# A change to a kernel

A Trainium2 kernel in raw Bass. Each change is traced through the code before it is run; then its result is given, and at the end why.

## The inputs

From the reference program:

~~~python
kernel_name = 'mk_xattn_ffn_d2_seqx_r4_b0ce83'
~~~

The reference program's inputs, by name, type and shape:

~~~text
x: float32 [16, 128, 256]
ctx_768: float32 [16, 128, 192]
L0_xattn_ln1_g: float32 [256]
L0_xattn_ln1_b: float32 [256]
L0_xattn_ln2_g: float32 [192]
L0_xattn_ln2_b: float32 [192]
L0_xattn_Wq: float32 [256, 256]
L0_xattn_bq: float32 [256]
L0_xattn_Wk: float32 [192, 256]
L0_xattn_bk: float32 [256]
L0_xattn_Wv: float32 [192, 256]
L0_xattn_bv: float32 [256]
L0_xattn_Wo: float32 [256, 256]
L0_xattn_bo: float32 [256]
L0_ffn_slot_init: float32 [64, 256]
L0_ffn_slot_scale: float32 [64, 1]
L0_ffn_w1: float32 [128, 512]
L0_ffn_b1: float32 [128]
L0_ffn_w2: float32 [64, 128]
L0_ffn_b2: float32 [64]
L0_ffn_gru_wih: float32 [768, 256]
L0_ffn_gru_whh: float32 [768, 256]
L0_ffn_gru_bih: float32 [768]
L0_ffn_gru_bhh: float32 [768]
L0_ffn_wv: float32 [256, 256]
L0_ffn_bv: float32 [256]
L0_ffn_wo: float32 [256, 256]
L0_ffn_bo: float32 [256]
L0_ffn_tau: float32 [1]
L1_xattn_Wq: float32 [256, 256]
L1_xattn_bq: float32 [256]
L1_xattn_Wk: float32 [192, 256]
L1_xattn_bk: float32 [256]
L1_xattn_Wv: float32 [192, 256]
L1_xattn_bv: float32 [256]
L1_xattn_W1: float32 [256, 512]
L1_xattn_b1: float32 [512]
L1_xattn_W2: float32 [512, 256]
L1_xattn_b2: float32 [256]
L1_ffn_gate_w: float32 [8, 256]
L1_ffn_w13_weight: float32 [8, 1024, 256]
L1_ffn_w2_weight: float32 [8, 256, 512]
~~~

## The kernel

This version passes the check below. Parts that the changes do not touch are left out, as marked.

~~~python
from contextlib import ExitStack
import numpy as np
import concourse.bass as bass
from concourse import mybir
F32 = mybir.dt.float32
ALU = mybir.AluOpType
ACT = mybir.ActivationFunctionType
AXX = mybir.AxisListType.X
P = 128
B, S, D = 16, 128, 256
DC = 192
KD = D // P
GB = 4
GT = GB * S
NG = B // GB
NSLOT, TOPK = 64, 8
NH, HD = 16, 16
HT8 = P // HD
# ... lines 19 to 25 stand in the diff
def columns(parts):
    at, out = 0, {}
    for name, n in parts:
        out[name] = (at, n)
        at += n
    return out, at
# ... lines 32 to 41 stand in the diff
    ("WqT", KD * D), ("WkT", KD * D), ("Wq", KD * D), ("Wo", KD * D), ("WvT", KD * D), ("Wv", KD * D),
    ("whh", KD * 3 * D), ("fwv", KD * D), ("fwoT", KD * D), ("slots", KD * NSLOT),
])
# ... lines 45 to 51 stand in the diff
        def sem(name):
            return stack.enter_context(nc.semaphore(name))
        ps = stack.enter_context(nc.psum_tensor("ps", [P, 8, 512], F32))
        EXP_N = KD * 2 * INTER + INTER // P * D
        experts = sb("experts", [P, NE * EXP_N])
        carve_at = [NE // 2 * EXP_N]
        def carve(n):
            at = carve_at[0]
            carve_at[0] += n
            assert carve_at[0] <= NE * EXP_N
            return experts[:, at:at + n]
        keep = sb("keep", [P, KEEP_N])
        rows = sb("rows", [P, ROWS_N])
        ring = sb("ring", [P, 6 * 1024])
        def kept(name, t=1):
            at, n = KEEP[name]
            v = keep[:, at:at + n]
            return v.rearrange("p (t n) -> p t n", t=t) if t > 1 else v
        def fold(name, t=KD):
            at, n = FOLD[name]
            return ring[:, at:at + n].rearrange("p (t n) -> p t n", t=t)
        def row(name):
            at, n = ROWS[name]
            return rows[:, at:at + n]
        assert FOLD_N <= 6 * 1024
        ident, ones = kept("ident"), kept("ones")
# ... lines 78 to 97 left out
        spare_hf = sb("HF", [P, H1 // P * GT])
# ... lines 99 to 101 left out
        HF, OT, xT0 = split(spare_hf[:, :], H1 // P), split(spare_ot[:, :], KD), split(XT0, KD)
# ... lines 103 to 114 left out
        KB = [split(ring[:, 1024 * n:1024 * n + 1024], HT8) for n in range(2)]
        PP = [split(ring[:, 1024 * n:1024 * n + 1024], HT8) for n in range(2, 4)]
        PQ = [split(ring[:, 1024 * n:1024 * n + 1024], HT8) for n in range(4, 6)]
# ... lines 118 to 121 left out
        minus_half = sb("minus_half", [P, GB])
        mark = sb("mark", [P, 1])
        nm = sb("nm", [P, GB])
        sm = sb("sm", [P, GB])
        m8 = sb("m8", [P, GB, 8])
# ... lines 127 to 150 stand in the diff
        at += 2 * ROW
        XIT = [keep[:, at + D * n:at + D * n + D].rearrange("p (k n) -> p k n", k=KD) for n in range(2)]
        at += 2 * D
        HA = [keep[:, at + INTER * n:at + INTER * n + INTER] for n in range(2)]
        HAT = [keep[:, at + INTER * n:at + INTER * n + INTER].rearrange("p (k n) -> p k n", k=INTER // P) for n in range(2, 4)]
        YO = [spare_ot[:, D * n:D * n + D] for n in range(2)]
        keep_in, fold_in, rows_in = sem("keep_in"), sem("fold_in"), sem("rows_in")
        keep_in2 = sem("keep_in2")
        x_in, c_in, y_in, stored = (sem(t) for t in ("x_in", "c_in", "y_in", "stored"))
        names = ("xh ch ch_pad xT_ps xT cT_ps cT q_ps q v_ps v s_ps nm p pT_ps pT o_ps "
                 "xh2 xT2_ps xT2 h_ps h lg_ps top ex al aT_ps aT si_ps gi gx_ps rz rz_act n_pre n_act sn sv_ps sv fo_ps x2 "
                 "xh3 xb xT3_ps xT3 k_ps k v1_ps v1 q1_ps q1 f_ps f y_ps xh4 xT4_ps xT4 gl_ps gl "
                 "kb sc_ps sub exp pt_ps pt ot_ps ot")
        names += "".join(f" var_{m} rs_{m}" for m in norms)
# ... lines 165 to 184 stand in the diff
                step(2 * m + 1, 1, m)
                step(2 * m + 2, 0, m + 1)
        def bank(k):
            return ps[:, k, :]
        def attend_bank(u):
            return 7 if u < UNITS - 1 else 3
        def halves(k):
            return ps[:, k:k + 2, :].rearrange("p t (h n) -> p (t h) n", h=2)
        block = stack.enter_context(nc.Block())
        @block.sync
        def _(sp):
            def rows_of(m, first=False):
                if not first:
                    sp.wait_ge(s["x2"], m)
                sp.dma_start(X0, x_g[m]).then_inc(x_in, 16)
                sp.dma_start(C, c_g[m]).then_inc(c_in, 16)
            def context_of(m, first=False):
                if not first:
                    sp.wait_ge(s["v1_ps"], m)
                sp.dma_start(YT, ctxT_d[m]).then_inc(y_in, 16)
            def store(n):
                sp.wait_ge(s["xh4"], n + 1)
                sp.dma_start(x3_g[n], X4[:, :, :]).then_inc(stored, 16)
                sp.dma_start(xh_g[n], XH4[:, :, :]).then_inc(stored, 16)
            rows_of(0, first=True)
            sp.dma_start(keep[:, 0:KEEP_A], keep_d[:, 0:KEEP_A]).then_inc(keep_in, 16)
            sp.dma_start(ring[:, 0:FOLD_N], fold_d).then_inc(fold_in, 16)
            sp.dma_start(rows[:, :], rows_d.partition_broadcast(P)).then_inc(rows_in, 16)
            sp.dma_start(keep[:, KEEP_A:KEEP_N], keep_d[:, KEEP_A:KEEP_N]).then_inc(keep_in2, 16)
            context_of(0, first=True)
            for n in range(NE // 2):
                sp.dma_start(experts[:, n * EXP_N:(n + 1) * EXP_N], experts_d[n]).then_inc(early_in[n], 16)
            with sp.Fori(0, LAST) as n:
                rows_of(n + 1)
                context_of(n + 1)
                store(n)
            sp.wait_ge(s["x2"], NG)
            for n in range(NE // 2):
                if n == NE // 2 - 1:
# ... lines 224 to 240 stand in the diff
        @block.gpsimd
        def _(pool):
            def root(n, name):
                pool.wait_ge(s["var_" + name], n + 1)
                pool.tensor_tensor(var[name][:, :], var[name][:, :], minus_half[:, :], ALU.pow).then_inc(s["rs_" + name], 1)
# ... lines 246 to 249 left out
            def spread_keys(n, u):
# ... lines 251 to 255 left out
                pool.tensor_tensor(KB[u % 2], KT[:, t, bb * S:(bb + 1) * S].unsqueeze(1).broadcast_to([P, HT8, S]),
                                   kept("head_mask").unsqueeze(2).broadcast_to([P, HT8, S]), ALU.mult).then_inc(s["kb"], 1)
            def add_bias(n):
                pool.wait_ge(s["xh3"], n + 1)
                pool.tensor_tensor(X1[:, :, :], X1[:, :, :],
                                   row("ab2").unsqueeze(1).broadcast_to([P, GB, D]), ALU.add).then_inc(s["xb"], 1)
            pool.memset(minus_half[:, :], -0.5).then_inc(half_set, 1)
            pool.wait_ge(half_set, 1)
# ... lines 264 to 272 stand in the diff
            with pool.Fori(0, LAST) as n:
                spread_keys(n, 0)
                roots_in(n + 1)
                for u in range(1, 6):
                    spread_keys(n, u)
# ... lines 278 to 280 left out
                add_bias(n)
                root(n, "xh4")
                root(n + 1, "xh3")
            for u in range(UNITS):
# ... lines 285 to 310 stand in the diff
                act.wait_ge(s["xT_ps"], m + 1)
                act.copy(xT0, ps[:, 0:2, :]).then_inc(s["xT"], 1)
            def context_turned(m):
                act.wait_ge(s["cT_ps"], m + 1)
                act.copy(CT[:, 0, :], bank(2))
                act.copy(CT[:, 1, :], bank(7)).then_inc(s["cT"], 1)
            def query(m):
                act.wait_ge(s["q_ps"], m + 1)
                for t in range(KD):
                    ins = act.activation(Q[:, t, :], bank(1 + t), ACT.Identity, bias=q_col[:, t:t + 1], scale=kept("ln2_g")[:, t:t + 1])
                ins.then_inc(s["q"], 1)
            def exp_scores(m):
                act.wait_ge(s["nm"], m + 1)
                for t in range(GB):
                    ins = act.activation(PR[:, t, :], bank(2)[:, t * S:(t + 1) * S], ACT.Exp, bias=nm[:, t:t + 1],
# ... lines 326 to 342 left out
            def shares_turned(m):
                act.wait_ge(s["aT_ps"], m + 1)
                for o in range(2):
                    ins = act.activation(AT[:, :, o, :], bank(0)[:, 0:2 * P].rearrange("p (h n) -> p h n", h=2),
                                         ACT.Copy, scale=kept("half_mask")[:, o:o + 1])
# ... lines 348 to 351 left out
            def candidate(m):
                act.wait_ge(s["n_pre"], m + 1)
                for t in range(KD):
                    ins = act.activation(NN[:, t, :], NN[:, t, :], ACT.Tanh, bias=kept("bih")[:, 4 + t:5 + t], scale=1.0)
                ins.then_inc(s["n_act"], 1)
            def key(n):
                act.wait_ge(s["k_ps"], n + 1)
                for k in range(KD):
                    ins = act.activation(KT[:, k, :], bank(5 + k), ACT.Identity, bias=kept("abk")[:, k:k + 1], scale=1.0)
                ins.then_inc(s["k"], 1)
            def rows3_turned(n):
                act.wait_ge(s["xT3_ps"], n + 1)
                act.copy(xT1[:, :, :], ps[:, 3:5, :]).then_inc(s["xT3"], 1)
            def query1(n):
                act.wait_ge(s["q1_ps"], n + 1)
                for t in range(KD):
                    ins = act.activation(Q1[:, t, :], bank(3 + t), ACT.Identity, bias=kept("abq")[:, t:t + 1], scale=1.0)
# ... lines 369 to 372 left out
            def probs1_turned(n, u):
# ... lines 374 to 376 left out
                act.copy(PQ[u % 2], ps[:, 5:7, :].rearrange("p t (h n) -> p (t h) n", h=4)).then_inc(s["pt"], 1)
            def hidden1(n):
                for m in range(H1 // P):
                    act.wait_ge(s["f_ps"], H1 // P * n + m + 1)
                    ins = act.activation(HF[:, m, :], bank(3 + m), ACT.Relu, bias=kept("ab1")[:, m:m + 1], scale=1.0)
                ins.then_inc(s["f"], 1)
            def rows4_turned(n):
                act.wait_ge(s["xT4_ps"], n + 1)
                act.copy(xT1[:, :, :], ps[:, 3:5, :]).then_inc(s["xT4"], 1)
# ... lines 386 to 394 stand in the diff
            probs_turned(0)
            act.wait_ge(keep_in2, 16)
            key(0)
            rows2_turned(0)
            hidden(0)
            exp_logits(0)
# ... lines 401 to 407 stand in the diff
                rows_turned(n + 1)
                context_turned(n + 1)
                exp1(n, 0)
                query(n + 1)
# ... lines 412 to 441 left out
            act.sem_inc(turns, 1)
            act.sem_inc(y_ok, 2)
            act.wait_ge(g_diff, 1)
            act.activation(prob, prob, ACT.Exp).then_inc(g_exp, 1)
            def turned(t, u):
                act.wait_ge(xt_ps, t + 1)
                act.copy(XIT[u], XT_PS.rearrange("p (k n) -> p k n", k=KD)).then_inc(xt, 1)
            def gate(t, u):
                act.wait_ge(gu_ps, t + 1)
                act.activation(HA[u], ps[:, 2 * u, :], ACT.Silu).then_inc(silu, 1)
# ... lines 452 to 455 left out
            def step(t, u, half):
                turned(t + 2, u)
                gate(t + 1, 1 - u)
                answer(t - 1, 1 - u)
# ... lines 460 to 464 left out
            tiles_of(act, step)
            gate(NT - 1, 0)
            for t in range(NT - 3, NT):
                answer(t, t % 2)
        @block.tensor
        def _(pe):
# ... lines 471 to 476 left out
            def turn_rows(src, banks):
                for k, o in enumerate(banks):
                    for t in range(GB):
                        ins = turn(bank(o)[:, t * S:(t + 1) * S], src[:, t, k * P:(k + 1) * P])
# ... lines 481 to 494 left out
            def value(m):
                pe.wait_ge(s["q"], m + 1)
                for t in range(GB):
                    ins = mm(halves(0)[:, t, :], [(CT[:, k, t * S:(t + 1) * S], vo[:, k, :]) for k in range(KD)])
                ins.then_inc(s["v_ps"], 1)
            def score(m):
                pe.wait_ge(s["q"], m + 1)
                for t in range(GB):
                    tok = slice(t * S, (t + 1) * S)
                    ins = mm(bank(2)[:, tok], [(Q[:, k, tok], CT[:, k, tok]) for k in range(KD)])
                ins.then_inc(s["s_ps"], 1)
            def turn_probs(m):
                pe.wait_ge(s["p"], m + 1)
                for t in range(GB):
                    ins = turn(bank(2)[:, t * S:(t + 1) * S], PR[:, t, :])
# ... lines 510 to 522 left out
            def logits(m):
                pe.wait_ge(s["h"], m + 1)
                for t in range(GB):
                    ins = mm(bank(2)[:, t * NSLOT:(t + 1) * NSLOT], [(HT[:, t * S:(t + 1) * S], kept("w2"))])
                ins.then_inc(s["lg_ps"], 1)
            def slot_inputs(m):
# ... lines 529 to 532 left out
                for k in range(KD):
                    for t in range(GB):
                        at = (k * GB + t) * NSLOT
                        mm(bank(1)[:, at:at + NSLOT], [(XH0[:, t, k * P:(k + 1) * P], AL[:, t, :])])
                mm(bank(2)[:, 0:GB * NSLOT], [(ones, AL.rearrange("p t n -> p (t n)"))]).then_inc(s["si_ps"], 1)
            def gates(m):
                pe.wait_ge(s["aT"], m + 1)
                pe.wait_ge(s["gi"], m + 1)
                for g, o in enumerate((0, 2, 1)):
                    for h in range(KD):
                        at = (g * KD + h) * P
                        ins = mm(bank(o)[:, h * 256:(h + 1) * 256], [(kept("wih", KD)[:, k, at:at + P], GI[:, k, :]) for k in range(KD)])
# ... lines 545 to 583 left out
            def turn_probs1(n, u):
# ... lines 585 to 589 left out
                for h in range(HT8):
                    ins = turn(ps[:, 5 + h // 4, h % 4 * S:(h % 4 + 1) * S], PP[u % 2][:, h, :])
                ins.then_inc(s["pt_ps"], 1)
            def attend1(n, u):
# ... lines 594 to 597 left out
                for st in range(4):
                    out = ps[32 * st:32 * st + 32, attend_bank(u), :]
                    mm(out[:, 0:S], [(V1[:, bb, o, 32 * (4 * t + st):32 * (4 * t + st) + 32], PQ[u % 2][:, 2 * st + o, :]) for o in range(2)])
                    ins = mm(out[:, S:2 * S], [(kept("ones_half", 2)[:, o, :], PQ[u % 2][:, 2 * st + o, :]) for o in range(2)])
                ins.then_inc(s["ot_ps"], 1)
            def hidden1(n):
                pe.wait_ge(s["ot"], UNITS * (n + 1))
                for m in range(H1 // P):
                    mm(bank(3 + m), [(kept("aW1", KD)[:, k, m * P:(m + 1) * P], OT[:, k, :]) for k in range(KD)]).then_inc(s["f_ps"], 1)
            def outputs1(n, half):
                if not half:
                    pe.wait_ge(s["f"], n + 1)
                for t in (2 * half, 2 * half + 1):
                    ins = mm(halves(3)[:, t, :], [(HF[:, k, t * S:(t + 1) * S], kept("aW2", H1 // P)[:, k, :]) for k in range(H1 // P)])
                if half:
# ... lines 613 to 616 left out
            def gate_logits(n):
                pe.wait_ge(s["xT4"], n + 1)
                for t in range(GB):
                    ins = mm(bank(7)[:, t * NE:(t + 1) * NE], [(xT1[:, k, t * S:(t + 1) * S], kept("gate", KD)[:, k, :]) for k in range(KD)])
                ins.then_inc(s["gl_ps"], 1)
            w1 = kept("w1", 4)
            pe.wait_ge(keep_in, 16)
# ... lines 624 to 627 left out
            for m in range(KD):
                mm(ps[:, 3, m * D:(m + 1) * D], [(WqT[:, k, m * P:(m + 1) * P], WkT[:, k, :]) for k in range(KD)])
                mm(ps[:, 4, m * D:(m + 1) * D], [(WvT[:, k, m * P:(m + 1) * P], Wo[:, k, :]) for k in range(KD)])
                mm(ps[:, 5, m:m + 1], [(Wq[:, k, m * P:(m + 1) * P], kept("ln1_b")[:, k:k + 1]) for k in range(KD)])
                mm(ps[:, 5, 2 + m:3 + m], [(Wv[:, k, m * P:(m + 1) * P], kept("ln2_b")[:, k:k + 1]) for k in range(KD)])
                ins = mm(ps[:, 6, m * D:(m + 1) * D], [(fold("fwv")[:, k, m * P:(m + 1) * P], fold("fwoT")[:, k, :]) for k in range(KD)])
# ... lines 634 to 636 left out
            for m in range(KD):
                mm(ps[:, 7, m:m + 1], [(WkT[:, k, m * P:(m + 1) * P], u_col[:, k:k + 1]) for k in range(KD)])
            mm(ps[:, 3, 0:D], [(spread[:, k, :], Wo[:, k, :]) for k in range(KD)]).then_inc(fold_ps, 1)
            query(0)
            pe.wait_ge(keep_in2, 16)
            mm(ps[:, 6, 0:1], [(w1[:, 2 + k, :], slot_mean[:, k:k + 1]) for k in range(KD)])
            mm(ps[:, 5, 0:D], [(spread[:, 2 + k, :], fold("fwoT")[:, k, :]) for k in range(KD)]).then_inc(fold_ps, 1)
            value(0)
            score(0)
            for m in range(6):
                ins = mm(ps[:, 4, m * NSLOT:(m + 1) * NSLOT], [(fold("whh")[:, k, m * P:(m + 1) * P], slots[:, k, :]) for k in range(KD)])
# ... lines 648 to 660 left out
            with pe.Fori(0, LAST) as n:
# ... lines 662 to 719 left out
            outputs1(LAST, 0)
            outputs1(LAST, 1)
            turn_x4(LAST)
            gate_logits(LAST)
            pe.wait_ge(picks, 1)
# ... lines 725 to 730 stand in the diff
            pe.wait_ge(routed, 1)
            def turn_in(t, u, half):
                pe.wait_ge(xi_in[u], 16 * (half + 1))
                if not isinstance(t, int) or t:
                    pe.wait_ge(xt, t)
                for k in range(KD):
                    ins = turn(XT_PS[:, k * P:(k + 1) * P], XI[u][:, k * P:(k + 1) * P])
                ins.then_inc(xt_ps, 1)
            def gate_up(t, u):
                at = pe.value_load(e_id[0:1, bass.ds(t, 1)], min_val=0, max_val=NE - 1) * EXP_N
                pe.wait_ge(xt, t + 1)
                for g in range(2):
                    for k in range(KD):
                        ins = pe.matmul(ps[:, 2 * u + g, :], XIT[u][:, k, :], experts[:, bass.ds(at + (2 * k + g) * INTER, INTER)],
                                        start=(k == 0), stop=(k == KD - 1))
                ins.then_inc(gu_ps, 1)
            def turn_act(t, u):
                pe.wait_ge(act_ok, t + 1)
                for k in range(INTER // P):
                    ins = turn(ps[:, 7, k * P:(k + 1) * P], HA[u][:, k * P:(k + 1) * P])
                ins.then_inc(ha_ps, 1)
            def down(t, u):
                at = pe.value_load(e_id[0:1, bass.ds(t, 1)], min_val=0, max_val=NE - 1) * EXP_N
                pe.wait_ge(y_ok, t + 1)
                pe.wait_ge(ha, t + 1)
                for k in range(INTER // P):
                    ins = pe.matmul(Y_PS[u], HAT[u][:, k, :], experts[:, bass.ds(at + 2 * KD * INTER + k * D, D)],
                                    start=(k == 0), stop=(k == INTER // P - 1))
                ins.then_inc(y_ps, 1)
            def step(t, u, half):
                turn_in(t + 2, u, half + 1)
                gate_up(t + 1, 1 - u)
                down(t - 1, 1 - u)
                turn_act(t, u)
# ... lines 765 to 770 left out
            tiles_of(pe, step)
            gate_up(NT - 1, 0)
            down(NT - 3, 0)
            turn_act(NT - 2, 1)
            down(NT - 2, 1)
            turn_act(NT - 1, 0)
            down(NT - 1, 0)
        @block.vector
        def _(dve):
            settle = dve.drain
            def spread_of(src, width, name, scale=1.0, eps=EPS):
# ... lines 782 to 787 left out
                dve.tensor_scalar(var[name][:, :], mv[name][:, :, 1], scale, eps, ALU.mult, ALU.add).then_inc(s["var_" + name], 1)
            def norm(n, src, out, width, name):
                dve.wait_ge(s["rs_" + name], n + 1)
                for t in range(GB):
                    ins = dve.tensor_scalar(out[:, t, 0:width], src[:, t, 0:width], mv[name][:, t, 0:1], var[name][:, t:t + 1],
                                            ALU.subtract, ALU.mult)
# ... lines 794 to 801 left out
            def value(m):
                dve.wait_ge(s["v_ps"], m + 1)
                dve.tensor_tensor(V, halves(0), vo_row[:, :].unsqueeze(1).broadcast_to([P, GB, D]), ALU.add).then_inc(s["v"], 1)
            def most(m):
# ... lines 806 to 808 left out
                dve.tensor_scalar(nm[:, :], nm[:, :], -float(D) ** -0.5, None, ALU.mult).then_inc(s["nm"], 1)
# ... lines 810 to 813 left out
            def add_attention(m):
                dve.wait_ge(s["o_ps"], m + 1)
                for t in range(GB):
                    dve.scalar_tensor_tensor(X0[:, t, :], halves(0)[:, t, :], sm[:, t:t + 1], X0[:, t, :], ALU.mult, ALU.add)
            def top(m):
                dve.wait_ge(s["lg_ps"], m + 1)
                dve.tensor_tensor(LG, split(bank(2)[:, 0:GB * NSLOT], GB), row("b2").unsqueeze(1).broadcast_to([P, GB, NSLOT]), ALU.add)
# ... lines 821 to 826 left out
                dve.tensor_scalar(nm[:, :], m8[:, :, 0], inv_tau[:, 0:1], -1.0, ALU.mult, ALU.mult).then_inc(s["top"], 1)
                settle()
                dve.tensor_tensor(MK, LK, LG, ALU.is_lt)
            def shares(m):
                settle()
                dve.wait_ge(s["ex"], m + 1)
                dve.tensor_tensor(EX, EX, MK, ALU.mult)
# ... lines 834 to 838 left out
                dve.tensor_tensor(AL, EX, sm[:, :].unsqueeze(2).broadcast_to([P, GB, NSLOT]), ALU.mult).then_inc(s["al"], 1)
            def slot_inputs(m):
# ... lines 841 to 845 left out
                dve.tensor_tensor(GI, split(bank(1), KD), RW.unsqueeze(1).broadcast_to([P, KD, 256]), ALU.mult).then_inc(s["gi"], 1)
            def per_batch(v):
                return v.rearrange("p (t n) -> p t n", t=GB)
            def for_batches(v):
                return v.unsqueeze(1).broadcast_to([P, GB, NSLOT])
# ... lines 851 to 857 left out
            def candidate(m):
                dve.wait_ge(s["rz_act"], m + 1)
                for k in range(KD):
                    dve.tensor_tensor(per_batch(NN[:, k, :]), per_batch(RZ[:, 0, k * 256:(k + 1) * 256]), for_batches(gh[:, 4 + k, :]), ALU.mult)
                settle()
                dve.tensor_tensor(NN, NN, split(bank(1), KD), ALU.add).then_inc(s["n_pre"], 1)
            def new_slots(m):
                dve.wait_ge(s["n_act"], m + 1)
                for k in range(KD):
                    dve.tensor_tensor(per_batch(DF[:, k, :]), for_batches(slots[:, k, :]), per_batch(NN[:, k, :]), ALU.subtract)
# ... lines 868 to 871 left out
            def slot_values(m):
                dve.wait_ge(s["sv_ps"], m + 1)
                dve.tensor_tensor(SV, split(bank(0), 2), fvo_row[:, :].unsqueeze(1).broadcast_to([P, 2, D]), ALU.add).then_inc(s["sv"], 1)
# ... lines 875 to 877 left out
            def value1(n):
                dve.wait_ge(s["v1_ps"], n + 1)
                dve.wait_ge(v1_zero, 1)
                for t in range(GB):
                    for o in range(2):
                        half = lambda v: v.rearrange("p (h n) -> p h n", n=32)[:, :, o * HD:(o + 1) * HD]
                        ins = dve.tensor_tensor(half(V1[:, t, o, :]), half(halves(5)[:, t, :]), half(row("abv")), ALU.add)
                ins.then_inc(s["v1"], 1)
            def shift(n, u, at=3):
# ... lines 887 to 892 left out
                dve.tensor_tensor(PP[u % 2], sc, mx[u % 2][:, :].unsqueeze(2).broadcast_to([P, HT8, S]), ALU.subtract).then_inc(s["sub"], 1)
            def divide(n, u):
# ... lines 895 to 899 left out
                dve.tensor_tensor(OT[:, t, bb * S:(bb + 1) * S], bank(o)[:, 0:S], rc[u % 2][:, :], ALU.mult).then_inc(s["ot"], 1)
            def add_outputs(n):
                dve.wait_ge(s["xb"], n + 1)
                dve.wait_ge(stored, 32 * (n + 1))
                dve.wait_ge(s["y_ps"], n + 1)
                dve.tensor_tensor(X4[:, :, :], X1[:, :, :], halves(3), ALU.add)
            def gate_logits(n):
                dve.wait_ge(s["gl_ps"], n + 1)
                dve.tensor_copy(gl[:, bass.ds(n * GB, GB), :], split(bank(7)[:, 0:GB * NE], GB)).then_inc(s["gl"], 1)
# ... lines 909 to 911 left out
            dve.wait_ge(keep_in, 16)
            dve.tensor_tensor(slots[:, :, :], fold("slots"), row("slot_scale").unsqueeze(1).broadcast_to([P, KD, NSLOT]), ALU.mult)
            dve.tensor_scalar(inv_tau[:, :], row("tau"), -1.0, None, ALU.mult)
            dve.tensor_copy(b_rz[:, :], kept("bhh"))
# ... lines 916 to 922 left out
            dve.tensor_tensor(b_rz[:, 0:4], b_rz[:, 0:4], kept("bih")[:, 0:4], ALU.add)
# ... lines 924 to 926 left out
            for m in range(KD):
                dve.tensor_scalar(qk[:, m, :], ps[:, 3, m * D:(m + 1) * D], kept("ln1_g")[:, m:m + 1], None, ALU.mult)
                dve.tensor_scalar(vo[:, m, :], ps[:, 4, m * D:(m + 1) * D], kept("ln2_g")[:, m:m + 1], None, ALU.mult)
            dve.tensor_copy(fvo[:, :, :], split(ps[:, 6, :], KD))
            dve.tensor_tensor(u_col[:, :], ps[:, 5, 0:KD], kept("bq"), ALU.add)
            dve.tensor_tensor(w_col[:, :], ps[:, 5, 2:2 + KD], kept("bv"), ALU.add)
            settle()
            for k in range(KD):
                dve.tensor_scalar(spread[:, k, :], ones, w_col[:, k:k + 1], None, ALU.mult)
                dve.tensor_scalar(spread[:, 2 + k, :], ones, kept("fbv")[:, k:k + 1], None, ALU.mult)
            settle()
            dve.tensor_copy(mark[:, :], w_col[:, 0:1]).then_inc(fold_ok, 1)
            dve.wait_ge(fold_ps, 2)
            dve.tensor_tensor(q_col[:, :], ps[:, 7, 0:KD], kept("ln2_g"), ALU.mult)
            dve.tensor_tensor(vo_row[:, :], ps[:, 3, 0:D], row("bo"), ALU.add)
            settle()
            dve.tensor_copy(mark[:, :], w_col[:, 0:1]).then_inc(fold_ok, 1)
# ... lines 944 to 946 left out
            dve.tensor_tensor(b1_col[:, :], ps[:, 6, 0:1], kept("b1"), ALU.add)
            dve.tensor_tensor(fvo_row[:, :], ps[:, 5, 0:D], row("fbo"), ALU.add)
            dve.tensor_tensor(gh[:, :, :], ps[:, 4, 0:6 * NSLOT].rearrange("p (m n) -> p m n", m=6),
                              b_rz[:, :].unsqueeze(2).broadcast_to([P, 6, NSLOT]), ALU.add)
            settle()
            dve.tensor_copy(mark[:, :], w_col[:, 0:1]).then_inc(fold_ok, 1)
# ... lines 953 to 969 left out
            with dve.Fori(0, LAST) as n:
# ... lines 971 to 1023 left out
            def over(v, n):
                return v.unsqueeze(2).broadcast_to([P, B, n])
            def ranks(v, n, before, out):
                one, two_ = (t[:, 0:B * n * n].rearrange("p (b e o) -> p b e o", b=B, e=n) for t in (cmp1, cmp2))
                other, own = v.unsqueeze(2).broadcast_to([P, B, n, n]), v.unsqueeze(3).broadcast_to([P, B, n, n])
                dve.tensor_tensor(one, other, own, ALU.is_gt)
                dve.tensor_tensor(two_, other, own, ALU.is_equal)
                settle()
                dve.tensor_tensor(two_, two_, kept(before, n).unsqueeze(1).broadcast_to([P, B, n, n]), ALU.mult)
# ... lines 1033 to 1039 left out
            dve.tensor_tensor(prob, gl[:, :, :], over(g_max, NE), ALU.subtract).then_inc(g_diff, 1)
            dve.wait_ge(g_exp, 1)
            dve.tensor_reduce(g_max, prob, AXX, ALU.add)
# ... lines 1043 to 1045 left out
            dve.tensor_tensor(prob, prob, over(g_max, NE), ALU.mult)
            settle()
            in_groups = lambda v: v.rearrange("p b (g e) -> p b g e", g=NGRP)
            dve.tensor_reduce(g_top, in_groups(prob), AXX, ALU.max)
            settle()
            ranks(g_top, NGRP, "before_group", r4)
            dve.tensor_scalar(g_ok, r4, float(NPICK), None, ALU.is_lt)
            settle()
            dve.tensor_tensor(in_groups(masked), in_groups(prob), g_ok.unsqueeze(3).broadcast_to([P, B, NGRP, NE // NGRP]), ALU.mult)
            settle()
            ranks(masked, NE, "before_expert", work)
            dve.tensor_scalar(picked, work, float(NPICK), None, ALU.is_lt).then_inc(picks, 1)
            dve.tensor_scalar(first, work, 0.0, None, ALU.is_equal)
            dve.tensor_scalar(second, work, 1.0, None, ALU.is_equal)
            settle()
            dve.tensor_tensor(prob, masked, picked, ALU.mult)
            settle()
            dve.tensor_reduce(w_sum, prob, AXX, ALU.add)
# ... lines 1064 to 1072 stand in the diff
            here, there, step = total, sums, 1
            while step < B:
                dve.tensor_copy(there[:, 0:step, :], here[:, 0:step, :])
                dve.tensor_tensor(there[:, step:B, :], here[:, step:B, :], here[:, 0:B - step, :], ALU.add)
                settle()
                here, there, step = there, (sums2 if there is sums else sums), 2 * step
            c816 = cmp1[:, 0:NE * B].rearrange("p (e t) -> p e t", e=NE)
            dve.tensor_tensor(c816, here[:, B - 1, :].unsqueeze(2).broadcast_to([P, NE, B]),
                              kept("tile_start").unsqueeze(1).broadcast_to([P, NE, B]), ALU.is_gt)
# ... lines 1082 to 1085 left out
            dve.tensor_tensor(c88, kept("before_expert", NE), n_tiles.unsqueeze(1).broadcast_to([P, NE, NE]), ALU.mult)
# ... lines 1087 to 1090 left out
            dve.tensor_scalar(t_off, t_off, float(P), None, ALU.mult)
            settle()
            ct8 = cmp1[:, 0:NT * NE].rearrange("p (t e) -> p t e", t=NT)
            dve.tensor_tensor(ct8, t_end.unsqueeze(1).broadcast_to([P, NT, NE]), kept("tile_no").unsqueeze(2).broadcast_to([P, NT, NE]), ALU.is_le)
            dve.tensor_tensor(place, here, total, ALU.subtract)
            settle()
            dve.tensor_reduce(e_flt, ct8, AXX, ALU.add)
            dve.tensor_tensor(place, place, ps[:, 0, 0:B * NE].rearrange("p (b e) -> p b e", b=B), ALU.add)
            settle()
            dve.tensor_scalar(e_id[:, :], e_flt, float(NE - 1), None, ALU.min)
            dve.tensor_scalar(e_min, e_flt, float(NE - 1), None, ALU.min)
            dve.tensor_tensor(place, place, t_off.unsqueeze(1).broadcast_to([P, B, NE]), ALU.add)
            settle()
            for k, which in enumerate((first, second)):
                dve.tensor_tensor(work, place, which, ALU.mult)
# ... lines 1106 to 1119 stand in the diff
                dve.wait_ge(silu, t + 1)
                dve.wait_ge(picked_ok, t + 1)
                dve.scalar_tensor_tensor(HA[u], HA[u], row_w[u][:, 0:1], ps[:, 2 * u + 1, :], ALU.mult, ALU.mult).then_inc(act_ok, 1)
            def turned(t, u):
                dve.wait_ge(ha_ps, t + 1)
# ... lines 1125 to 1131 stand in the diff
                turned(t, u)
                number(t - 1, 1 - u)
            pick(0, 0, 0)
            pick(1, 1, 0)
            gated(0, 0)
# ... lines 1137 to 1139 left out
            tiles_of(dve, step)
            gated(NT - 1, 0)
            for t in range(NT - 3, NT):
                if t > NT - 3:
                    turned(t, t % 2)
                number(t, t % 2)
def packed(parts, width, arrays):
    out = np.zeros((P, width), np.float32)
    for name, (at, n) in parts.items():
        out[:, at:at + n] = np.reshape(arrays[name], (P, n))
    return out
def tiles(w):
    k = -(-w.shape[0] // P)
    full = np.zeros((k * P, w.shape[1]), w.dtype)
    full[:w.shape[0]] = w
    return full.reshape(k, P, w.shape[1]).transpose(1, 0, 2)
def wide(w, n):
    full = np.zeros((w.shape[0], n), w.dtype)
    full[:, :w.shape[1]] = w
    return full
def kernel(**inputs):
    import concourse.bacc as bacc
    from concourse.bass_utils import run_bass_kernel_spmd
    v = {k: np.asarray(a) for k, a in inputs.items()}
    A, Fn, L, M = (lambda n: v["L0_xattn_" + n]), (lambda n: v["L0_ffn_" + n]), (lambda n: v["L1_xattn_" + n]), (lambda n: v["L1_ffn_" + n])
    col = lambda w: tiles(w.reshape(-1, 1))[:, :, 0]
    half = np.zeros((P, 2, 32), np.float32)
    half[:, 0, :HD] = 1
    half[:, 1, HD:] = 1
    keep = packed(KEEP, KEEP_N, {
        "ident": np.eye(P, dtype=np.float32), "ones": np.ones((P, P), np.float32), "ones_half": half,
        "head_mask": np.kron(np.eye(HT8, dtype=np.float32), np.ones((HD, 1), np.float32)),
        "half_mask": np.kron(np.eye(2, dtype=np.float32), np.ones((NSLOT, 1), np.float32)),
        "w1": tiles(Fn("w1").T), "w2": Fn("w2").T, "wih": tiles(Fn("gru_wih").T),
        "aWq": tiles(L("Wq")), "aWk": tiles(L("Wk")), "aWv": tiles(L("Wv")), "aW1": tiles(L("W1")), "aW2": tiles(L("W2")),
        "gate": tiles(M("gate_w").T),
        "upper": np.triu(np.ones((P, P), np.float32), 1),
        "before_group": np.tile(np.tril(np.ones((NGRP, NGRP), np.float32), -1).reshape(1, -1), (P, 1)),
# ... lines 1178 to 1184 stand in the diff
    })
    fold = packed(FOLD, FOLD_N, {
        "WqT": tiles(A("Wq").T), "WkT": tiles(wide(A("Wk").T, D)), "Wq": tiles(A("Wq")), "Wo": tiles(A("Wo")),
        "WvT": tiles(wide(A("Wv").T, D)), "Wv": tiles(A("Wv")), "whh": tiles(Fn("gru_whh").T),
        "fwv": tiles(Fn("wv")), "fwoT": tiles(Fn("wo").T), "slots": tiles(Fn("slot_init").T),
    })
    rows = np.zeros((ROWS_N,), np.float32)
    for name, a in (("bo", A("bo")), ("slot_scale", Fn("slot_scale")), ("b2", Fn("b2")), ("tau", Fn("tau")),
                    ("fbo", Fn("bo")), ("abv", L("bv")), ("ab2", L("b2"))):
        at, n = ROWS[name]
        rows[at:at + n] = a.reshape(-1)
    ctx = v["ctx_768"]
    ctxT = tiles(ctx.reshape(B * S, DC).T).reshape(P, KD, NG, GT).transpose(2, 0, 1, 3)
    experts = np.concatenate([
        M("w13_weight").transpose(0, 2, 1).reshape(NE, KD, P, 2 * INTER).transpose(0, 2, 1, 3).reshape(NE, P, -1),
        M("w2_weight").transpose(0, 2, 1).reshape(NE, INTER // P, P, D).transpose(0, 2, 1, 3).reshape(NE, P, -1)], axis=2)
    arrays = {"x": v["x"], "ctx": ctx, "ctxT": ctxT, "keep": keep, "fold": fold, "rows": rows, "experts": experts}
    nc = bacc.Bacc("TRN2", target_bir_lowering=False, num_devices=1)
    args, feed = [], {}
    for name, a in arrays.items():
        a = np.ascontiguousarray(a)
        feed["in_" + name] = a
# ... lines 1207 to 1213 stand in the diff
~~~

## The check

Each version is built for the chip and then run in the instruction-level simulator with its race detector on. The run must end, and the outputs must be finite and agree with the reference within bounds. A version can fail by a data race, a semaphore race, a deadlock, NaN or inf, wrong values, a read of memory that it has not written, or a refusal by the build. The simulator fills memory that was never written with NaN and refuses most reads of bytes that still belong to an earlier tile.

## Change 1, to the kernel above

~~~diff
--- before.py
+++ after.py
@@ -19,7 +19,7 @@
 H1 = 2 * D
 NE, INTER = 8, 512
 NGRP, NPICK = 4, 2
-ROW = 268
+ROW = D + NE
 NT = B * S * NPICK // P + NE - 1
 EPS = 1e-5
 NEG = -3.0e38
@@ -32,10 +32,10 @@
 KEEP, KEEP_N = columns([
     ("ident", P), ("ones", P), ("ones_half", 2 * 32), ("head_mask", HT8), ("half_mask", 2),
     ("ln1_g", KD), ("ln1_b", KD), ("ln2_g", KD), ("ln2_b", KD), ("bq", KD), ("bv", KD),
-    ("b1", 1), ("bih", 6), ("bhh", 6), ("fbv", KD), ("abq", KD), ("abk", KD), ("ab1", H1 // P), ("spare_no", 1),
+    ("b1", 1), ("bih", 6), ("bhh", 6), ("fbv", KD), ("abq", KD), ("abk", KD), ("ab1", H1 // P), ("row_next", 1), ("hole_row", 1),
     ("w1", 4 * P), ("w2", NSLOT), ("wih", KD * 3 * D), ("aWq", KD * D), ("aWk", KD * D), ("aWv", KD * D),
     ("aW1", KD * H1), ("aW2", H1 // P * D), ("gate", KD * NE),
-    ("upper", P), ("before_group", NGRP * NGRP), ("before_expert", NE * NE), ("tile_start", B), ("tile_no", NT), ("expert_no", NE), ("row_no", B),
+    ("upper", P), ("col_no", P), ("before_group", NGRP * NGRP), ("before_expert", NE * NE), ("tile_start", B), ("tile_no", NT), ("tile_first", NT), ("expert_no", NE),
 ])
 KEEP_A = KEEP["w1"][0]
 FOLD, FOLD_N = columns([
@@ -45,7 +45,7 @@
 ROWS, ROWS_N = columns([
     ("bo", D), ("slot_scale", NSLOT), ("b2", NSLOT), ("tau", 1), ("fbo", D), ("abv", D), ("ab2", D),
 ])
-def build(nc, x_d, ctx_d, ctxT_d, keep_d, fold_d, rows_d, experts_d, x3_d, xh_d, sent_d, out_d):
+def build(nc, x_d, ctx_d, ctxT_d, keep_d, fold_d, rows_d, experts_d, x3_d, xh_d, out_d):
     with ExitStack() as stack:
         def sb(name, shape, dt=F32):
             return stack.enter_context(nc.sbuf_tensor(name, shape, dt))
@@ -127,24 +127,30 @@
         mx = [sb(f"mx{n}", [P, HT8]) for n in range(2)]
         rc = [sb(f"rc{n}", [P, P]) for n in range(2)]
         gl = sb("gl", [P, B, NE])
-        XA = ring[:, 0:B * ROW].rearrange("p (b n) -> p b n", b=B)
+        PICKS = NPICK * B
+        BF16 = mybir.dt.bfloat16
+        hot = ring[:, 0:PICKS * P // 2].bitcast(BF16).rearrange("p (k n) -> p k n", k=PICKS)
+        hot_tile = ring[:, PICKS * P // 2:PICKS * P // 2 + PICKS * NT].bitcast(BF16).rearrange("p (k v t) -> p k v t", k=PICKS, v=2)
         cmp1, cmp2 = (V1[:, 2 * h:2 * h + 2, :, :].rearrange("p t o n -> p (t o n)") for h in range(2))
         spare = [spare_hf[:, 128 * n:128 * n + 128] for n in range(16)]
         prob, masked, first, second, picked, sums, sums2, total, place, work = (v.rearrange("p (b e) -> p b e", b=B) for v in spare[:10])
+        one_hot = ring[:, 4096:4096 + PICKS * NT // 2].bitcast(BF16).rearrange("p (k t) -> p k t", k=PICKS)
         g_top, r4, g_ok = (v[:, 0:B * NGRP].rearrange("p (b g) -> p b g", b=B) for v in spare[10:13])
         cols = spare[13]
         g_max, n_tiles, t_off, t_end, e_flt = cols[:, 0:B], cols[:, B:B + NE], cols[:, 24:32], cols[:, 32:40], cols[:, 40:40 + NT]
         pos = spare[14][:, 0:2 * B].rearrange("p (k b) -> p k b", k=2)
         w_sum = spare[14][:, 2 * B:3 * B]
+        col_at, tile_at = (spare[14][:, n * B:(n + 2) * B] for n in (3, 5))
+        hole = spare[15][:, NT:2 * NT]
         e_min = spare[15][:, 0:NT]
-        pos_i = sb("pos_i", [P, 2, B], mybir.dt.int32)
+        at_i = sb("at_i", [P, PICKS], mybir.dt.int32)
         e_id = sb("e_id", [P, NT], mybir.dt.int32)
         blank = sb("blank", [P, ROW])
         tile_hot = sb("tile_hot", [P, NT, NE])
-        row_no = sb("row_no", [P, NT])
+        row_no = sb("row_no", [P, NT + 2], mybir.dt.int32)
         row_w = [sb(f"row_w{u}", [P, 1]) for u in range(2)]
         row_w8 = [sb(f"row_w8{u}", [P, NE]) for u in range(2)]
-        row_i = [sb(f"row_i{u}", [P, 1], mybir.dt.int32) for u in range(2)]
+        row_in, row_out = ([sb(f"{t}{u}", [P, 1], mybir.dt.int32) for u in range(2)] for t in ("row_in", "row_out"))
         at = KEEP["wih"][0]
         assert KEEP["aW2"][0] + KEEP["aW2"][1] - at >= 2 * (ROW + D + 2 * INTER)
         XI = [keep[:, at + ROW * n:at + ROW * (n + 1)] for n in range(2)]
@@ -165,20 +171,20 @@
         s = {n: sem("s_" + n) for n in names.split()}
         fold_ps, fold_ok = sem("fold_ps"), sem("fold_ok")
         v1_zero, half_set = sem("v1_zero"), sem("half_set")
-        blank_set, sent_blank = sem("blank_set"), sem("sent_blank")
+        blank_set, hot_ok, placed = sem("blank_set"), sem("hot_ok"), sem("placed")
         early_in, late_in = ([sem(f"expert_in{n}") for n in range(h * NE // 2, (h + 1) * NE // 2)] for h in range(2))
-        xa_in, xa_ok = sem("xa_in"), sem("xa_ok")
+        weights_ok, weights_in, asked = sem("weights_ok"), sem("weights_in"), sem("asked")
         g_diff, g_exp, picks, counted, routed = (sem(t) for t in ("g_diff", "g_exp", "picks", "counted", "routed"))
-        rows_sent = sem("rows_sent")
         xi_in = [sem(f"xi_in{u}") for u in range(2)]
         xt_ps, xt, gu_ps, silu, act_ok, ha_ps, ha, y_ps, y_ok, picked_ok, no_ok, turns, added = (
             sem("e_" + t) for t in ("xt_ps", "xt", "gu_ps", "silu", "act_ok", "ha_ps", "ha", "y_ps", "y_ok", "picked_ok", "no_ok", "turns", "added"))
         out_done = sem("out_done")
         x_g = x_d.rearrange("(g b) p d -> g p b d", b=GB)
         c_g = ctx_d.rearrange("(g b) p d -> g p b d", b=GB)
-        x3_g, xh_g = (t.rearrange("(g b) p d -> g p b d", b=GB) for t in (x3_d[0:B * S, :].rearrange("(b p) d -> b p d", b=B), xh_d))
-        sent_t = sent_d.rearrange("(t p) d -> t p d", p=P)
+        x3_g, xh_g = (t.rearrange("(g b) p d -> g p b d", b=GB)
+                       for t in (v[0:B * S, 0:D].rearrange("(b p) d -> b p d", b=B) for v in (x3_d, xh_d)))
         LAST, UNITS = NG - 1, 2 * GB
+        AHEAD = 4
         XT_PS, Y_PS = ps[:, 4, 0:D], [ps[:, 5 + u, 0:D] for u in range(2)]
         def tiles_of(eng, step):
             with eng.Fori(0, (NT - 3) // 2) as m:
@@ -224,17 +230,8 @@
                     sp.wait_ge(s["sc_ps"], UNITS * NG)
                 sp.dma_start(experts[:, (NE // 2 + n) * EXP_N:(NE // 2 + n + 1) * EXP_N], experts_d[NE // 2 + n]).then_inc(late_in[n], 16)
             store(LAST)
-            sp.wait_ge(stored, 32 * (NG + 1))
-            sp.dma_start(XA[:, :, 0:D], xh_d.rearrange("b p d -> p b d")).then_inc(xa_in, 16)
-            sp.wait_ge(rows_sent, 16 * NPICK * B)
-            for u in range(2):
-                sp.dma_start(XI[u], sent_t[u]).then_inc(xi_in[u], 16)
-            def step(t, u, half):
-                sp.wait_ge(picked_ok, t + 1)
-                sp.wait_ge(xt_ps, t + 1)
-                sp.dma_start(XI[u], sent_t[t + 2]).then_inc(xi_in[u], 16)
-            step(0, 0, 0)
-            tiles_of(sp, step)
+            sp.wait_ge(weights_ok, 1)
+            sp.dma_start(xh_d[0:B * S, D:ROW].rearrange("(b p) e -> p b e", b=B), prob).then_inc(weights_in, 16)
             sp.wait_ge(added, 16 * NT)
             sp.dma_start(out_d.rearrange("(g b) p d -> g (b p d)", g=B), x3_d[0:B * S, :].rearrange("(g p) d -> g (p d)", g=B)).then_inc(out_done, 16)
             sp.wait_ge(out_done, 16)
@@ -264,9 +261,6 @@
             pool.memset(blank[:, :], 0.0).then_inc(blank_set, 1)
             roots_in(0)
             pool.memset(V1[:, :, :, :], 0.0).then_inc(v1_zero, 1)
-            pool.wait_ge(blank_set, 1)
-            pool.wait_ge(keep_in, 16)
-            pool.tensor_copy(blank[:, D:D + 1], kept("spare_no")).then_inc(blank_set, 1)
             pool.wait_ge(rows_in, 16)
             root(0, "xh2")
             root(0, "xh3")
@@ -285,26 +279,33 @@
                 spread_keys(LAST, u)
             add_bias(LAST)
             root(LAST, "xh4")
-            pool.wait_ge(xa_in, 16)
-            pool.wait_ge(xa_ok, 1)
-            pool.wait_ge(routed, 1)
-            pool.wait_ge(sent_blank, 16)
-            for k in range(NPICK):
-                for t in range(B):
-                    pool.indirect_dma_start(out=sent_d, out_offset=bass.IndirectOffsetOnAxis(ap=pos_i[:, k, t:t + 1], axis=0),
-                                            in_=XA[:, t, :], in_offset=None).then_inc(rows_sent, 16)
-            def add(t, u, half):
+            def fetch(t, u):
+                if not isinstance(t, int) or t >= 2:
+                    pool.wait_ge(picked_ok, t - 1)
+                    pool.wait_ge(xt_ps, t - 1)
+                    pool.sem_inc(asked, 1)
+                pool.indirect_dma_start(out=XI[u], out_offset=None, in_=xh_d,
+                                        in_offset=bass.IndirectOffsetOnAxis(ap=row_in[u][:, 0:1], axis=0)).then_inc(xi_in[u], 16)
+            def add(t, u):
                 pool.wait_ge(y_ok, t + 3)
                 if not isinstance(t, int) or t:
                     pool.wait_ge(added, 16 * t)
                 pool.wait_ge(no_ok, t + 1)
                 pool.sem_inc(turns, 1)
-                pool.indirect_dma_start(out=x3_d, out_offset=bass.IndirectOffsetOnAxis(ap=row_i[u][:, 0:1], axis=0),
+                pool.indirect_dma_start(out=x3_d, out_offset=bass.IndirectOffsetOnAxis(ap=row_out[u][:, 0:1], axis=0),
                                         in_=YO[u], in_offset=None, compute_op=ALU.add).then_inc(added, 16)
-            add(0, 0, 0)
-            tiles_of(pool, add)
-            for t in range(NT - 2, NT):
-                add(t, t % 2, t // 2)
+            pool.wait_ge(stored, 32 * (NG + 1))
+            pool.wait_ge(weights_in, 16)
+            pool.wait_ge(routed, 1)
+            for t in range(AHEAD + 1):
+                fetch(t, t % 2)
+            add(0, 0)
+            with pool.Fori(0, (NT - 1 - AHEAD) // 2) as m:
+                for t, u in ((2 * m + AHEAD + 1, 1), (2 * m + AHEAD + 2, 0)):
+                    fetch(t, u)
+                    add(t - AHEAD, u)
+            for t in range(NT - AHEAD, NT):
+                add(t, t % 2)
         @block.scalar
         def _(act):
             def rows_turned(m):
@@ -386,9 +387,9 @@
             act.wait_ge(keep_in, 16)
             rows_turned(0)
             context_turned(0)
-            act.wait_ge(blank_set, 2)
-            for h in range(2):
-                act.dma_start(x3_d[B * S + h * P // 2:B * S + (h + 1) * P // 2, :], blank[h * P // 2:(h + 1) * P // 2, 0:D]).then_inc(stored, 16)
+            act.wait_ge(blank_set, 1)
+            act.dma_start(x3_d[B * S:B * S + P, :], blank[:, 0:D]).then_inc(stored, 16)
+            act.dma_start(xh_d[B * S:B * S + P, :], blank[:, :]).then_inc(stored, 16)
             act.wait_ge(fold_ok, 2)
             query(0)
             exp_scores(0)
@@ -401,7 +402,6 @@
             shares_turned(0)
             gates(0)
             candidate(0)
-            act.dma_start(sent_t.rearrange("t p d -> p t d"), blank[:, :].unsqueeze(1).broadcast_to([P, NT, ROW])).then_inc(sent_blank, 16)
             with act.Fori(0, LAST) as n:
                 rows3_turned(n)
                 query1(n)
@@ -725,6 +725,11 @@
             flat = picked.rearrange("p b e -> p (b e)")
             mm(ps[:, 0, 0:B * NE], [(kept("upper"), flat)])
             mm(ps[:, 1, 0:B * NE], [(ones, flat)]).then_inc(counted, 1)
+            for k in range(PICKS):
+                if k % B == 0:
+                    pe.wait_ge(hot_ok, k // B + 1)
+                ins = pe.matmul(ps[:, 2, 0:2 * NT], hot[:, k, :], hot_tile[:, k, :, :].rearrange("p v t -> p (v t)"), start=(k == 0), stop=(k == PICKS - 1))
+            ins.then_inc(placed, 1)
             for n in range(NE // 2):
                 pe.wait_ge(early_in[n], 16)
                 pe.wait_ge(late_in[n], 16)
@@ -1064,9 +1069,7 @@
             settle()
             dve.reciprocal(w_sum, w_sum)
             settle()
-            dve.tensor_tensor(XA[:, :, D + 1:D + 1 + NE], prob, over(w_sum, NE), ALU.mult)
-            dve.memset(XA[:, :, D + 1 + NE:ROW], 0.0)
-            dve.tensor_copy(XA[:, :, D:D + 1], kept("row_no").unsqueeze(2)).then_inc(xa_ok, 1)
+            dve.tensor_tensor(prob, prob, over(w_sum, NE), ALU.mult).then_inc(weights_ok, 1)
             dve.wait_ge(counted, 1)
             dve.tensor_copy(total, ps[:, 1, 0:B * NE].rearrange("p (b e) -> p b e", b=B))
             settle()
@@ -1106,14 +1109,44 @@
                 settle()
                 dve.tensor_reduce(pos[:, k, :], work, AXX, ALU.add)
                 settle()
-            dve.tensor_copy(pos_i[:, :, :], pos).then_inc(routed, 1)
+            at = pos.rearrange("p k b -> p (k b)")
+            dve.tensor_copy(at_i[:, :], at)
+            settle()
+            dve.tensor_scalar(at_i[:, :], at_i[:, :], P - 1, None, ALU.bitwise_and)
+            settle()
+            dve.tensor_copy(col_at, at_i[:, :])
+            settle()
+            dve.tensor_tensor(tile_at, at, col_at, ALU.subtract)
+            settle()
+            dve.tensor_tensor(one_hot, kept("tile_first").unsqueeze(1).broadcast_to([P, PICKS, NT]),
+                              tile_at.unsqueeze(2).broadcast_to([P, PICKS, NT]), ALU.is_equal)
+            settle()
+            dve.tensor_scalar(hot_tile[:, :, 0, :], one_hot, kept("row_next"), None, ALU.mult)
+            for k in range(NPICK):
+                of_k = slice(k * B, (k + 1) * B)
+                dve.tensor_tensor(hot_tile[:, of_k, 1, :], one_hot[:, of_k, :], kept("tile_start").unsqueeze(2).broadcast_to([P, B, NT]), ALU.mult)
+            settle()
+            for k in range(NPICK):
+                dve.tensor_tensor(hot[:, k * B:(k + 1) * B, :], kept("col_no").unsqueeze(1).broadcast_to([P, B, P]),
+                                  col_at[:, k * B:(k + 1) * B].unsqueeze(2).broadcast_to([P, B, P]), ALU.is_equal).then_inc(hot_ok, 1)
             dve.tensor_tensor(tile_hot[:, :, :], e_min.unsqueeze(2).broadcast_to([P, NT, NE]),
                               kept("expert_no").unsqueeze(1).broadcast_to([P, NT, NE]), ALU.is_equal)
-            settle()
+            dve.memset(row_no[:, NT:NT + 2], 0)
+            dve.wait_ge(placed, 1)
+            dve.tensor_scalar(hole, ps[:, 2, 0:NT], 0.0, kept("hole_row"), ALU.is_equal, ALU.mult)
+            settle()
+            dve.scalar_tensor_tensor(hole, ps[:, 2, 0:NT], -1.0, hole, ALU.add, ALU.add)
+            settle()
+            dve.tensor_tensor(row_no[:, 0:NT], hole, ps[:, 2, NT:2 * NT], ALU.add)
+            settle()
+            dve.tensor_copy(row_in[0][:, :], row_no[:, 0:1])
+            dve.tensor_copy(row_in[1][:, :], row_no[:, 1:2])
+            settle()
+            dve.tensor_copy(mark[:, :], w_sum[:, 0:1]).then_inc(routed, 1)
             def pick(t, u, half):
                 dve.wait_ge(xi_in[u], 16 * (half + 1))
-                dve.tensor_tensor(row_w8[u][:, :], tile_hot[:, bass.ds(t, 1), :].rearrange("p t e -> p (t e)"), XI[u][:, D + 1:D + 1 + NE], ALU.mult)
-                dve.tensor_copy(row_no[:, bass.ds(t, 1)], XI[u][:, D:D + 1])
+                dve.tensor_tensor(row_w8[u][:, :], tile_hot[:, bass.ds(t, 1), :].rearrange("p t e -> p (t e)"), XI[u][:, D:ROW], ALU.mult)
+                dve.tensor_copy(row_in[u][:, :], row_no[:, bass.ds(t + 2, 1)])
                 settle()
                 dve.tensor_reduce(row_w[u][:, :], row_w8[u][:, :], AXX, ALU.add).then_inc(picked_ok, 1)
             def gated(t, u):
@@ -1125,7 +1158,7 @@
                 dve.tensor_copy(HAT[u], ps[:, 7, :].rearrange("p (k n) -> p k n", k=INTER // P)).then_inc(ha, 1)
             def number(t, u):
                 dve.wait_ge(turns, t + 1)
-                dve.tensor_copy(row_i[u][:, :], row_no[:, bass.ds(t, 1)]).then_inc(no_ok, 1)
+                dve.tensor_copy(row_out[u][:, :], row_no[:, bass.ds(t, 1)]).then_inc(no_ok, 1)
             def step(t, u, half):
                 pick(t + 2, u, half + 1)
                 gated(t + 1, 1 - u)
@@ -1178,7 +1211,8 @@
         "before_expert": np.tile(np.tril(np.ones((NE, NE), np.float32), -1).reshape(1, -1), (P, 1)),
         "tile_start": np.tile(P * np.arange(B, dtype=np.float32), (P, 1)), "tile_no": np.tile(np.arange(NT, dtype=np.float32), (P, 1)),
         "expert_no": np.tile(np.arange(NE, dtype=np.float32), (P, 1)),
-        "row_no": np.arange(B * S, dtype=np.float32).reshape(B, S).T, "spare_no": B * S + np.arange(P, dtype=np.float32),
+        "col_no": np.tile(np.arange(P, dtype=np.float32), (P, 1)), "tile_first": np.tile(P * np.arange(NT, dtype=np.float32), (P, 1)),
+        "row_next": 1 + np.arange(P, dtype=np.float32), "hole_row": B * S + 1 + np.arange(P, dtype=np.float32),
         "ln1_g": col(A("ln1_g")), "ln1_b": col(A("ln1_b")), "ln2_g": col(A("ln2_g")), "ln2_b": col(A("ln2_b")),
         "bq": col(A("bq")), "bv": col(A("bv")), "b1": col(Fn("b1")), "bih": col(Fn("gru_bih")), "bhh": col(Fn("gru_bhh")),
         "fbv": col(Fn("bv")), "abq": col(L("bq")), "abk": col(L("bk")), "ab1": col(L("b1")),
@@ -1207,7 +1241,7 @@
         args.append(nc.dram_tensor("in_" + name, a.shape, mybir.dt.from_np(a.dtype), kind="ExternalInput").ap())
     out = nc.dram_tensor("out_x", (B, S, D), F32, kind="ExternalOutput").ap()
     scratch = [nc.dram_tensor(name, shape, F32, kind="Internal").ap()
-               for name, shape in (("rows3", (B * S + P, D)), ("normed3", (B, S, D)), ("dispatched", (NT * P, ROW)))]
+               for name, shape in (("rows3", (B * S + P, D)), ("normed3", (B * S + P, ROW)))]
     build(nc, *args, *scratch, out)
     r = run_bass_kernel_spmd(nc, [feed], core_ids=[0])
     return r.results[0]["out_x"]
~~~

### Trace

1. Hunks in order.
 - ROW goes 268 -> 264.
 - KEEP drops `spare_no` and `row_no`, gains `row_next`, `hole_row`, `col_no` and `tile_first`.
 - `build` loses `sent_d`.
 - `XA` is replaced by bf16 views `hot`, `hot_tile` and `one_hot` in `ring`. `col_at`, `tile_at` and `hole` go in `spare[14]` and `spare[15]`. `at_i`, `row_in` and `row_out` are new, and `row_no` becomes int32 with NT+2 columns.
 - New semaphores: `hot_ok`, `placed`, `weights_ok`, `weights_in`, `asked`.
 - `xh_d` becomes (2176, 264).
 - SP drops the XA load and the XI loop, and stores `prob` into `xh_d`.
 - Pool drops the scatter and gains `fetch`, with AHEAD = 4.
 - ScalarE's blank DMAs change.
 - PE gains 32 matmuls into bank 2.
 - DVE builds row numbers; `pick` and `number` change. The host arrays follow.

2. Sizes. NT = 32+7 = 39 and PICKS = 32. `hot` is 2048 words, or 4096 bf16 = 32*128. `hot_tile` is words 2048..3295, or 2496 bf16 = 32*2*39. `one_hot` is words 4096..4719, or 1248 bf16 = 32*39. All are inside 6144 and disjoint. In `spare[14]`, `pos` is 0..31, `w_sum` 32..47, `col_at` 48..79 and `tile_at` 80..111. In `spare[15]`, `e_min` is 0..38 and `hole` 39..77. No overlap. KEEP grows by 1+128+39-16 = 152 words, 608 bytes; the SBUF total cannot be formed because allocations are left out.

3. Is `ring` still in use when DVE writes it? The earlier tenants KB, PP and PQ are read by PE for attention. DVE's divides follow `ot_ps` (the wait itself is in left-out lines), and `picks`/`counted` from PE come after `gate_logits(LAST)`, so `dve.wait_ge(counted, 1)` orders everything. Closed.

4. Row arithmetic. Positions are below 4992, so they are exact in fp32 and int32. `at_i & 127` is the column, if the integer immediate reaches the engine raw; the Trainium skill states that in bit-vector mode an immediate is a raw 32-bit pattern, and `P - 1` is a Python int with int32 input and output. `tile_at` is then 128*tile, matched against `tile_first`. For bf16, `row_next` is 1..128 and `tile_start` is 0..1920 in multiples of 128 (at most four significant bits). Both are exact.

5. Matmul. Position (tile t, column m) receives exactly one pick, so `ps[m,2,t]` = p+1 and `ps[m,2,39+t]` = 128*b. Start is only at k = 0 and writes all 78 columns, so holes are 0. `hole` gives 2049+p where the value is 0. Adding ps-1 gives p for a real row and 2048+p for a hole; adding the second half gives 128b+p or 2048+p. All indices are at most 2175, inside `xh_d` and `x3_d`. Each DVE instruction has one PSUM tensor input. Index k*B+b matches between `hot` and `hot_tile`.

6. Ordering around bank 2. `hot_tile` is followed by `settle()` before the `hot` writes that increment `hot_ok` to 1 and 2; PE waits `k // B + 1`. DVE reads bank 2 after `placed`. `gate_up(1,1)` overwrites bank 2, but PE first passes `pe.wait_ge(routed, 1)`, which DVE raises after its last bank 2 read and a `settle()`. `e_id` is also written before it. Closed by that wait.

7. Keep columns. `row_next` and `hole_row` stand before `w1`, under `keep_in`, which DVE waits. `col_no` and `tile_first` lie in the second load with `before_expert` and `tile_start`; DVE has no printed wait on `keep_in2`. However, `s["k"]` comes from ScalarE after `act.wait_ge(keep_in2, 16)`, and the chain of attention semaphores leads to DVE. Pool lost its `keep_in` wait, yet it reads `head_mask` in `spread_keys`. The key tile it reads comes from ScalarE's `key`, issued after `keep_in` and `keep_in2`, so `k` carries the order (its wait is among the left-out lines). Closed as far as printed.

8. `blank_set`. The memset brings it to 1 and ScalarE waits 1; nothing else printed waits for 2. The two blank DMAs give `stored` 32; four stores give 128 more, so 32*(4+1) = 160 holds. `add_outputs(0)` waits 32, and `store(0)` needs `xh4` = 1, which comes later, so no foreign increment can meet it.

9. DRAM `xh_d`. Stores write columns 0..255 of rows 0..2047. The SP DMA writes columns 256..263 from `prob` (16*8 per partition) after `weights_ok`, and the blank DMA writes rows 2048..2175 over 264 columns. Every byte is covered. Is the weights DMA racing `store(LAST)`? Nothing orders them, but the bytes are disjoint: 256 of each 264 words against the other 8. A detector comparing only outer ranges would object; one comparing bytes would not. Pool waits `stored` 160 and `weights_in` 16 before any gather. `prob` is not written again in the printed lines.

10. Gather slots. `fetch(t)` for t >= 2 waits `picked_ok` and `xt_ps` at t-1, that is `pick(t-2)` and `turn_in(t-2)`, the readers of XI[u]. `pick(t-2)` also writes `row_in[u]` = `row_no[t]`, settled before the increment. It writes only after `xi_in[u]`, so the previous gather has finished reading its indices. First trips: `fetch(0)` and `fetch(1)` use the copies made before `routed`. Slot 0, `pick(4)`: wait 48, fetches 0, 2, 4. In the last loop trip m = 17, `pick(38,0,19)` waits 320; fetches 0,2..38 are 20, giving 320. `row_no` is read up to index 40, which is the memset pad. The next increment on a slot needs the previous pick, so no semaphore race.

11. Pool loop. It has (39-1-4)//2 = 17 trips: fetch 5..38 and add 1..34, then the tail adds 35..38. Parity of u matches since AHEAD is even. Could `fetch` ahead of `add` deadlock? `add(0)` needs `number(0)`, in DVE step 1 after `pick(3)`; fetches 0..4 are issued. `fetch(t+4)` precedes `add(t)` and needs `pick(t+2)`, behind `number(t-2)`. That needs `turns` t-1: one from ScalarE plus adds 0..t-3, already passed. On PE, `turn_in(t+2)` is behind `down(t-2)`, which needs `y_ok` t-1, i.e. ScalarE's 2 plus answers up to t-4. A middle case, t = 20: `fetch(24)` needs `pick(22)` and `turn_in(22)`, with adds through 19 issued. No cycle. `asked` has no printed waiter, so it is harmless.

12. `row_out[u]`: `number(t)` waits `turns` t+1, meaning `add(t-1)` has passed `added` 16*(t-1), so DMA t-2 has finished reading. The accumulating DMAs stay serial through `added`. Hole rows carry zero data and zero weights, so spare rows get finite zeros.

13. Reused `keep`: from `wih` to the end of `aW2` there are 5120 words, against 2*(264+256+1024) = 3088. Pool's first write into XI follows `routed`, after all those weights were read. In DVE the local `at` is rebound; printed earlier uses are only a parameter of `shift`.

14. Weighing. No fault follows from the printed lines. The riskiest new access is the gather into XI[u] through `row_in[u]`, closed by `pool.wait_ge(picked_ok, t - 1)` with `xt_ps`. What remains is the interleaved column write of step 9, the bitwise immediate and the unseen SBUF total. A pass is the forecast.

Verdict before the run: it passes the check (chance of passing: 82 in 100).

### Result

The version passed the check.

## Why change 1 passed

A near version failed with a data race:

~~~text
RaceCondition: Single-core race (core 0)
WRITE(ring) without proper synchronization with prior op READ(ring) which is DVE instruction #669, but this WRITE is only synchronized with DVE instructions through #668.
Prior Instruction I-2722 : DVE TensorScalarPtr out=[dt.bfloat16@ring_set+4096:[[12288, 128], [78, 32], [1, 39]]] in=[dt.bfloat16@ring_set+4135:[[12288, 128], [78, 32], [1, 39]], dt.float32@keep_set+365:[[6517, 128], [1, 1]]] op0=AluOpType.mult reverse0=False op1=AluOpType.bypass reverse1=False apply_transpose=False is_tensor_scalar_addr=False is_scalar_tensor_tensor=False is_tensor_tensor_scan=False negate_second_output=False 
[cut]
~~~

From that version to this one:

~~~diff
--- before.py
+++ after.py
@@ -135,4 +135,5 @@
         spare = [spare_hf[:, 128 * n:128 * n + 128] for n in range(16)]
         prob, masked, first, second, picked, sums, sums2, total, place, work = (v.rearrange("p (b e) -> p b e", b=B) for v in spare[:10])
+        one_hot = ring[:, 4096:4096 + PICKS * NT // 2].bitcast(BF16).rearrange("p (k t) -> p k t", k=PICKS)
         g_top, r4, g_ok = (v[:, 0:B * NGRP].rearrange("p (b g) -> p b g", b=B) for v in spare[10:13])
         cols = spare[13]
@@ -1118,12 +1119,11 @@
             dve.tensor_tensor(tile_at, at, col_at, ALU.subtract)
             settle()
-            one_hot, row_hot = hot_tile[:, :, 1, :], hot_tile[:, :, 0, :]
             dve.tensor_tensor(one_hot, kept("tile_first").unsqueeze(1).broadcast_to([P, PICKS, NT]),
                               tile_at.unsqueeze(2).broadcast_to([P, PICKS, NT]), ALU.is_equal)
             settle()
-            dve.tensor_scalar(row_hot, one_hot, kept("row_next"), None, ALU.mult)
+            dve.tensor_scalar(hot_tile[:, :, 0, :], one_hot, kept("row_next"), None, ALU.mult)
             for k in range(NPICK):
-                of_k = one_hot[:, k * B:(k + 1) * B, :]
-                dve.tensor_tensor(of_k, of_k, kept("tile_start").unsqueeze(2).broadcast_to([P, B, NT]), ALU.mult)
+                of_k = slice(k * B, (k + 1) * B)
+                dve.tensor_tensor(hot_tile[:, of_k, 1, :], one_hot[:, of_k, :], kept("tile_start").unsqueeze(2).broadcast_to([P, B, NT]), ALU.mult)
             settle()
             for k in range(NPICK):
~~~

The easiest place to break is the expansion of `one_hot` into the two halves of `hot_tile`. No `settle()` stands between `dve.tensor_scalar(hot_tile[:, :, 0, :], one_hot, ...)` and the two `dve.tensor_tensor(hot_tile[:, of_k, 1, :], one_hot[:, of_k, :], ...)`. It holds because `one_hot = ring[:, 4096:4096 + PICKS * NT // 2]` occupies words 4096 to 4719, while `hot_tile` occupies 2048 to 3295. All three instructions only read `one_hot`, and they write disjoint parts of `hot_tile`.

In the near version `one_hot` was `hot_tile[:, :, 1, :]`. DVE #669 (I-2722) writes at bf16 element 4096 and reads at 4135, which is 4096 + 39, that second half. The undrained next statement multiplied `of_k` in place. The writer's own line is cut from the message, but its write is ordered only through #668, and the only `ring` writes between #669 and the next `settle()` are those in-place `tensor_tensor`s.

The rule comes from the message: a write over bytes that an earlier DVE instruction reads can be reported as a race unless it is synchronized with that read, even on one queue. The Trainium skill's VectorE page describes a pipeline drain after each op but adds that a next op that is not held starts earlier; the hazard it reports as measured between two such ops is read-after-write. Whether the near version would harm a chip is not run and unclear.

The trace in hindsight. The forecast was right. Step 2 decided it by finding the three ring views disjoint, though no step tested the missing `settle()` between the reader of `one_hot` and the writes after it. Step 3, "`picks`/`counted` from PE": `picks` is raised by DVE on the `picked` instruction and waited for by PE; only `counted` is PE's. Step 5, "receives exactly one pick": at most one, since 32 * 128 = 4096 picks fill 39 * 128 = 4992 positions and leave 896 holes. The result settles step 9's doubt about the interleaved `xh_d` columns in the checker, step 4's integer immediate in the simulator, and step 2's unseen SBUF total. Steps 3 and 7 rested partly on left-out lines.

To carry over. When a buffer is expanded by several Vector instructions with no drain between them, check for each write whether an earlier undrained instruction reads those bytes; in-place reuse of one half, as in the near version, needs a wait or an explicit drain, or a separate source.
